# A change to a kernel

A Trainium2 kernel in raw Bass. Each change is traced through the code before it is run; then its result is given, and at the end why.

## The inputs

From the reference program:

~~~python
kernel_name = 'mk_conv_attn_hybrid_d2_conv_nhwc256_r2_bd814d'
~~~

The reference program's inputs, by name, type and shape:

~~~text
x: float32 [4, 32, 32, 128]
L0_conv_Wq: float32 [128, 128]
L0_conv_Wk: float32 [128, 128]
L0_conv_Wv: float32 [128, 128]
L0_conv_w_lr: float32 [128]
L0_conv_w_forget: float32 [128]
L0_conv_w_eta: float32 [128]
L0_conv_w1_0: float32 [128, 256]
L0_conv_w2_0: float32 [256, 128]
L0_conv_w1_1: float32 [128, 256]
L0_conv_w2_1: float32 [256, 128]
L1_attn_Wt: float32 [128, 32]
L1_attn_Wx: float32 [128, 32]
L1_attn_bh: float32 [32]
L1_attn_Wa: float32 [32, 1]
L1_attn_ba: float32 [1]
L1_ffn_Wr: float32 [128, 8]
L1_ffn_br: float32 [8]
L1_ffn_ln_g: float32 [8, 128]
L1_ffn_ln_b: float32 [8, 128]
L1_ffn_W1: float32 [8, 128, 512]
L1_ffn_b1: float32 [8, 512]
L1_ffn_W2: float32 [8, 512, 128]
L1_ffn_b2: float32 [8, 128]
~~~

## The kernel

This version passes the check below. Parts that the changes do not touch are left out, as marked.

~~~python
from contextlib import ExitStack
import concourse.bass as bass
from concourse import mybir
F32 = mybir.dt.float32
ALU = mybir.AluOpType
ACT = mybir.ActivationFunctionType
AX = mybir.AxisListType
B, T, C, D = 4, 32, 32, 128
S = T * C
NT = B * S // 128
DE = 256
NC_E = DE // 128
U = 32
WIN = 32
E = 8
H = 512
MAX_LR = 0.1
GELU_C = 0.7978845608028654
GELU_A = 0.044715
C_ID, C_MEAN, C_GRP, C_BAND, C_EDGE, C_RANK, C_SEL = 0, 128, 256, 384, 544, 800, 808
C_ALL = C_SEL + 512
PARAMS = ("21", "11", "10", "20")
def prepare(nc, st, sb, inp, consts):
    sem = lambda name: st.enter_context(nc.semaphore(name))
    NP = 3 * D + 3
    with ExitStack() as ctx:
        xs = ctx.enter_context(nc.sbuf_tensor("xs", [128, T, 128], F32))
        xf = ctx.enter_context(nc.sbuf_tensor("xf", [128, T, B, C], F32))
        xg = ctx.enter_context(nc.sbuf_tensor("xg", [128, T, B, C], F32))
        proj = ctx.enter_context(nc.sbuf_tensor("proj", [128, T, NP], F32))
        wcat = ctx.enter_context(nc.sbuf_tensor("wcat", [128, NP], F32))
        bst = ctx.enter_context(nc.sbuf_tensor("bst", [128, B, 2, 6], F32))
        mv = ctx.enter_context(nc.sbuf_tensor("mv", [128, B, 2], F32))
        me = ctx.enter_context(nc.sbuf_tensor("me", [128, B, 2], F32))
        ge = ctx.enter_context(nc.sbuf_tensor("ge", [128, B, 2], F32))
        gvar = ctx.enter_context(nc.sbuf_tensor("gvar", [128, B], F32))
        gsd = ctx.enter_context(nc.sbuf_tensor("gsd", [128, B], F32))
        grs = ctx.enter_context(nc.sbuf_tensor("grs", [128, B], F32))
        gneg = ctx.enter_context(nc.sbuf_tensor("gneg", [128, B], F32))
        ss = ctx.enter_context(nc.sbuf_tensor("ss", [128, T, 2], F32))
        sn = ctx.enter_context(nc.sbuf_tensor("sn", [128, T, 2], F32))
        sig = ctx.enter_context(nc.sbuf_tensor("sig", [128, 3, T], F32))
        ps = [ctx.enter_context(nc.psum_tensor(f"pp{i}", [128, 512], F32)) for i in range(8)]
        load_x, load_c, load_w, load_p = sem("load_x"), sem("load_c"), sem("load_w"), sem("load_p")
# ... lines 45 to 51 left out
        with nc.Block() as block:
            @block.sync
            def _(sp):
                xv = inp["x"].rearrange("b t c d -> b c t d")
                for b in range(B):
                    sp.dma_start(xs[32 * b:32 * b + 32, :, :], xv[b]).then_inc(load_x, 16)
                sp.dma_start(sb["cst"][:, :], consts).then_inc(load_c, 16)
                sp.dma_start(sb["x1"][:, :, :], inp["x"].rearrange("b t c d -> (b t c) d").rearrange("(n p) d -> p n d", p=128)).then_inc(sb["load_xb"], 16)
            @block.scalar
            def _(act):
                for a, k in ((0, "L0_conv_Wq"), (128, "L0_conv_Wk"), (256, "L0_conv_Wv")):
                    act.dma_start(wcat[:, a:a + 128], inp[k]).then_inc(load_w, 16)
                for i, k in enumerate(("L0_conv_w_lr", "L0_conv_w_forget", "L0_conv_w_eta")):
                    act.dma_start(wcat[:, 384 + i:385 + i], inp[k].rearrange("(d a) -> d a", a=1)).then_inc(load_w, 16)
                for k, src in (("10", "L0_conv_w1_0"), ("11", "L0_conv_w1_1")):
                    act.dma_start(sb["first" + k][:, :], inp[src]).then_inc(load_p, 16)
                for k, src in (("20", "L0_conv_w2_0"), ("21", "L0_conv_w2_1")):
                    act.dma_start(sb["first" + k][:, :].rearrange("p (h d) -> p h d", h=2),
                                  inp[src].rearrange("(h p) d -> p h d", p=128)).then_inc(load_p, 16)
                for g in range(T // 4):
                    act.wait_ge(xt_done, g + 1)
                    nc.scalar.copy(xf[:, 4 * g:4 * g + 4, :, :].rearrange("p t b c -> p (t b c)"), ps[g % 4][:, :]).then_inc(xf_ready, 1)
                act.wait_ge(gn_chain, 5)
                nc.scalar.activation(gsd[:, :], gvar[:, :], ACT.Sqrt).then_inc(gn_sqrt, 1)
                for t in range(T):
                    act.wait_ge(proj_done, t + 1)
                    nc.scalar.copy(proj[:, t, :], ps[t % 4][:, 0:NP]).then_inc(proj_ready, 1)
                act.wait_ge(proj_ready, T)
                nc.scalar.activation(xs[:, :, :], proj[:, :, 0:128], ACT.Square).then_inc(sq_ready, 1)
                act.wait_ge(xg_ready, B)
                nc.scalar.activation(xf[:, :, :, :].rearrange("p t b c -> p t (b c)"), proj[:, :, 128:256], ACT.Square).then_inc(sq_ready, 1)
                act.wait_ge(nrm_chain, 1)
                nc.scalar.activation(sn[:, :, :], ss[:, :, :], ACT.Sqrt).then_inc(nrm_sqrt, 1)
                nc.scalar.activation(sig[:, :, :], proj[:, :, 384:387].rearrange("p t g -> p g t"), ACT.Sigmoid).then_inc(sig_ready, 1)
                for g in range(T // 4):
                    act.wait_ge(qk_turned, 2 * g + 2)
                    nc.scalar.copy(sb["kf"][:, 4 * g:4 * g + 4, :].rearrange("p t n -> p (t n)"), ps[4 + g % 2][:, :]).then_inc(qk_ready, 1)
                act.wait_ge(load_p, 16 * 4)
            @block.tensor
            def _(pe):
                cst = sb["cst"]
                ident = cst[:, C_ID:C_ID + 128]
                pe.wait_ge(load_c, 16)
                pe.wait_ge(load_x, 64)
                for t in range(T):
                    if t % 4 == 0 and t >= 16:
                        pe.wait_ge(xf_ready, t // 4 - 3)
                    i = nc.tensor.transpose(ps[(t // 4) % 4][:, 128 * (t % 4):128 * (t % 4) + 128], xs[:, t, :], ident)
                    if t % 4 == 3:
                        i.then_inc(xt_done, 1)
                pe.wait_ge(gn_chain, 3)
                pe.wait_ge(xf_ready, T // 4)
                nc.tensor.matmul(ps[7][:, 0:2 * B], cst[:, C_GRP:C_GRP + 128],
                                 me[:, :, :].rearrange("p b s -> p (b s)"), start=True, stop=True).then_inc(gn_sum, 1)
                pe.wait_ge(xg_ready, B)
                pe.wait_ge(load_w, 16 * 6)
                for t in range(T):
                    if t >= 4:
                        pe.wait_ge(proj_ready, t - 3)
                    nc.tensor.matmul(ps[t % 4][:, 0:NP], xg[:, t, :, :].rearrange("p b c -> p (b c)"), wcat[:, :],
                                     start=True, stop=True).then_inc(proj_done, 1)
                pe.wait_ge(sig_ready, 1)
                for b in range(B):
                    nc.tensor.matmul(ps[6][:, 64 * b:64 * b + 64], cst[:, C_SEL + 128 * b:C_SEL + 128 * b + 128],
                                     sig[:, 1:3, :].rearrange("p g t -> p (g t)"), start=True, stop=True)
                nc.tensor.matmul(ps[6][:, 256:256 + T], cst[:, C_MEAN:C_MEAN + 128], sig[:, 0, :],
                                 start=True, stop=True).then_inc(gate_done, 1)
                pe.wait_ge(qk_normed, 1)
                for g in range(T // 4):
                    if g >= 2:
                        pe.wait_ge(qk_ready, g - 1)
                    for j in range(2):
                        if g >= 2:
                            pe.wait_ge(q_copied, g - 1)
                        for i in range(4):
                            t = 4 * g + i
                            src = proj[:, t, 0:128] if j == 0 else sb["ktok"][:, t, :]
                            m = nc.tensor.transpose(ps[(0 if j == 0 else 4) + g % 2][:, 128 * i:128 * i + 128], src, ident)
                        m.then_inc(qk_turned, 1)
            @block.vector
            def _(dve):
# ... lines 133 to 170 left out
                dve.wait_ge(nrm_sqrt, 1)
                nc.vector.tensor_scalar(sn[:, :, :], sn[:, :, :], 1e-12, None, ALU.max).then_inc(nrm_chain, 1)
                dve.wait_ge(nrm_chain, 2)
                nc.vector.reciprocal(sn[:, :, :], sn[:, :, :]).then_inc(nrm_chain, 1)
# ... lines 175 to 180 left out
                for b in range(B):
                    nc.vector.tensor_copy(sb["coef"][:, :, b], gates[:, b, 1, :])
                    nc.vector.tensor_scalar(sb["coef"][:, :, 4 + b], gates[:, b, 0, :], -1.0, 1.0, ALU.mult, ALU.add)
                nc.vector.tensor_scalar(sb["coef"][:, :, 8], ps[6][:, 256:256 + T], -MAX_LR * 2.0 / (C * D), None, ALU.mult).then_inc(coef_ready, 1)
                dve.wait_ge(coef_ready, 1)
                nc.vector.tensor_tensor(sb["vs"][:, :, :], proj[:, :, 256:384], sb["coef"][:, :, 8:9].to_broadcast([128, T, 128]), ALU.mult)
# ... lines 187 to 190 left out
def learn(nc, st, sb):
    sem = lambda name: st.enter_context(nc.semaphore(name))
    with ExitStack() as ctx:
        def buf(name, shape):
            return ctx.enter_context(nc.sbuf_tensor("l_" + name, shape, F32))
        W = {k: sb["w" + k] for k in PARAMS}
        M = {k: buf("m" + k, [128, B, 256]) for k in PARAMS}
        WT = {k: buf("wt" + k, [128, B, 256]) for k in ("21", "11", "20")}
        Q = {k: buf("q" + k, [128, B, 256]) for k in ("21", "11", "20")}
# ... lines 200 to 208 left out
        def bank(name, n=1):
            return ctx.enter_context(nc.psum_tensor("lp_" + name, [128, 512 * n], F32))
        ps_a, ps_b, ps_h, ps_t = bank("a"), bank("b"), bank("h"), bank("t")
# ... lines 212 to 224 left out
        w_ready = {k: sem("l_w" + k) for k in PARAMS}
# ... lines 226 to 231 left out
        def grad_bank(b):
            return ps_g[b // 2][:, 512 * (b % 2):512 * (b % 2) + 256]
        def rows(b):
            return slice(32 * b, 32 * b + 32)
        def step_of(t, k):
            return sb[k][:, bass.ds(t, 1), :].rearrange("p a n -> p (a n)")
        with nc.Block() as block:
            @block.gpsimd
            def _(pool):
                def update(t, k, n, q):
                    for h in range(2):
                        pool.wait_ge(mom_ready, t * 16 + 16 + 4 * (n - 1) + 2 * h + 2)
                        pool.wait_ge(kept, t * 3 + q)
                        b = slice(2 * h, 2 * h + 2)
                        nc.gpsimd.tensor_tensor(W[k][:, b, :], Q[k][:, b, :], M[k][:, b, :], ALU.add).then_inc(w_ready[k], 1)
                nc.gpsimd.tensor_copy(kt[:, :], sb["kf"][:, 0, :]).then_inc(kt_in, 1)
                with pool.Fori(0, T) as t:
                    pool.wait_ge(mm_done, t * 7 + A0)
                    nc.gpsimd.tensor_copy(kt[:, :], sb["kf"][:, bass.ds(t + 1, 1), :].rearrange("p a n -> p (a n)")).then_inc(kt_in, 1)
                    update(t, "21", G21, 1)
                    update(t, "11", G11, 2)
                    update(t, "20", G20, 3)
# ... lines 254 to 479 left out
def read_out(nc, st, sb, inp):
    sem = lambda name: st.enter_context(nc.semaphore(name))
    with ExitStack() as ctx:
        def buf(name, shape):
            return ctx.enter_context(nc.sbuf_tensor("r_" + name, shape, F32))
# ... lines 485 to 489 left out
        ps_a0, ps_a1 = (ctx.enter_context(nc.psum_tensor("rp_a" + n, [128, 1024], F32)) for n in "01")
        ps_h, ps_z, ps_x = (ctx.enter_context(nc.psum_tensor("rp_" + n, [128, 512], F32)) for n in "hzx")
# ... lines 492 to 494 left out
        a0_done, h_done, a1_done, z_done, x_done = (sem("r_" + n) for n in ("a0", "h", "a1", "z", "x"))
        g0_ready, g1_ready, h_ready, z_ready = (sem("r_" + n) for n in ("g0r", "g1r", "hr", "zr"))
        x1_ready, st_ready, mv_ready = sem("r_x1"), sem("r_st"), sem("r_mv")
        N = B * S // 512
        order = ("10", "20", "11", "21")
        def q(n):
            return sb["qf"][:, n // 2, 16 * (n % 2):16 * (n % 2) + 16, :].rearrange("p t c -> p (t c)")
        with nc.Block() as block:
            @block.scalar
            def _(act):
                for k in range(N + 2):
                    if k < N:
                        act.wait_ge(a0_done, k + 1)
                        if k >= 2:
                            act.wait_ge(h_done, k - 1)
                        nc.scalar.activation(g0[k % 2][:, :], ps_a0[:, :], ACT.Gelu_apprx_tanh).then_inc(g0_ready, 1)
                    if k >= 2:
                        n = k - 2
                        act.wait_ge(a1_done, n + 1)
                        if n >= 2:
                            act.wait_ge(z_done, n - 1)
                        nc.scalar.activation(g1[n % 2][:, :], ps_a1[:, :], ACT.Gelu_apprx_tanh).then_inc(g1_ready, 1)
            @block.tensor
            def _(pe):
                ident = sb["cst"][:, C_ID:C_ID + 128]
                for i, k, p in ((2, "20", ps_z), (4, "21", ps_x)):
                    pe.wait_ge(wf_ready, i)
                    for h in range(2):
                        m = nc.tensor.transpose(p[:, 128 * h:128 * h + 128], wm[k][:, 128 * h:128 * h + 128], ident)
                    m.then_inc(wm_turned, 1)
                for k in range(N + 4):
                    if k < N:
                        pe.wait_ge(wf_ready, 1)
                        if k >= 1:
                            pe.wait_ge(g0_ready, k)
                        for h in range(2):
                            i = nc.tensor.matmul(ps_a0[:, 512 * h:512 * h + 512], wf["10"][:, 128 * h:128 * h + 128], q(k),
                                                 start=True, stop=True)
                        i.then_inc(a0_done, 1)
                    if 1 <= k <= N:
                        n = k - 1
                        pe.wait_ge(wt_copied, 1)
                        pe.wait_ge(g0_ready, n + 1)
                        if n >= 1:
                            pe.wait_ge(h_ready, n)
                        for h in range(2):
                            i = nc.tensor.matmul(ps_h[:, :], wf["20"][:, 128 * h:128 * h + 128], g0[n % 2][:, 512 * h:512 * h + 512],
                                                 start=h == 0, stop=h == 1)
                        i.then_inc(h_done, 1)
                    if 2 <= k <= N + 1:
                        n = k - 2
                        pe.wait_ge(wf_ready, 3)
                        pe.wait_ge(h_ready, n + 1)
                        if n >= 1:
                            pe.wait_ge(g1_ready, n)
                        for h in range(2):
                            i = nc.tensor.matmul(ps_a1[:, 512 * h:512 * h + 512], wf["11"][:, 128 * h:128 * h + 128], h1[n % 4][:, :],
                                                 start=True, stop=True)
                        i.then_inc(a1_done, 1)
                    if 3 <= k <= N + 2:
                        n = k - 3
                        pe.wait_ge(wt_copied, 2)
                        pe.wait_ge(g1_ready, n + 1)
                        if n >= 1:
                            pe.wait_ge(z_ready, n)
                        for h in range(2):
                            i = nc.tensor.matmul(ps_z[:, :], wf["21"][:, 128 * h:128 * h + 128], g1[n % 2][:, 512 * h:512 * h + 512],
                                                 start=h == 0, stop=h == 1)
                        i.then_inc(z_done, 1)
                    if 4 <= k:
                        n = k - 4
                        pe.wait_ge(z_ready, n + 1)
                        if n >= 1:
                            pe.wait_ge(x1_ready, n)
                        for i in range(4):
                            m = nc.tensor.transpose(ps_x[:, 128 * i:128 * i + 128], z[n % 2][:, 128 * i:128 * i + 128], ident)
                        m.then_inc(x_done, 1)
            @block.vector
            def _(dve):
                for i, k in enumerate(order):
                    w = wm.get(k, wf[k])
                    nc.vector.tensor_reduce(w[:, :], sb["w" + k][:, :, :].rearrange("p b n -> p n b"), AX.X, ALU.add).then_inc(wf_sum, 1)
                    dve.wait_ge(wf_sum, i + 1)
                    nc.vector.tensor_scalar(w[:, :], w[:, :], 1.0 / B, None, ALU.mult).then_inc(wf_ready, 1)
                    if k in wm:
                        dve.wait_ge(wm_turned, 1 if k == "20" else 2)
                        nc.vector.tensor_copy(wf[k][:, :], ps_z[:, 0:256] if k == "20" else ps_x[:, 0:256]).then_inc(wt_copied, 1)
                for k in range(1, N + 5):
                    if k <= N:
                        n = k - 1
                        dve.wait_ge(h_done, n + 1)
                        if n >= 4:
                            dve.wait_ge(a1_done, n - 3)
                            dve.wait_ge(z_ready, n - 3)
                        nc.vector.tensor_tensor(h1[n % 4][:, :], ps_h[:, :], q(n), ALU.add).then_inc(h_ready, 1)
                    if 3 <= k <= N + 2:
                        n = k - 3
                        dve.wait_ge(z_done, n + 1)
                        dve.wait_ge(h_ready, n + 1)
                        if n >= 2:
                            dve.wait_ge(x_done, n - 1)
                        nc.vector.tensor_tensor(z[n % 2][:, :], ps_z[:, :], h1[n % 4][:, :], ALU.add).then_inc(z_ready, 1)
                    if 4 <= k <= N + 3:
                        n = k - 4
                        dve.wait_ge(x_done, n + 1)
                        dve.wait_ge(sb["load_xb"], 16)
                        x1 = sb["x1"][:, 4 * n:4 * n + 4, :].rearrange("p t f -> p (t f)")
                        nc.vector.tensor_tensor(x1, ps_x[:, :], x1, ALU.add).then_inc(x1_ready, 1)
                    if 5 <= k:
                        n = k - 5
                        dve.wait_ge(x1_ready, n + 1)
                        for i in range(4):
                            m = nc.vector.bn_stats(bst[:, 4 * n + i, :], sb["x1"][:, 4 * n + i, :])
                        m.then_inc(st_ready, 1)
                        dve.wait_ge(st_ready, n + 1)
                        for i in range(4):
                            m = nc.vector.bn_aggr(sb["mv"][:, 4 * n + i, :], bst[:, 4 * n + i, :])
                        m.then_inc(mv_ready, 1)
def attend(nc, st, sb, inp):
    sem = lambda name: st.enter_context(nc.semaphore(name))
    HALF = WIN // 2
    QL, QN = WIN - 1, (WIN - 1) + S + WIN
    R = 6
    SPAN = S + WIN
    NTB = S // 128
    with ExitStack() as ctx:
        def buf(name, shape):
            return ctx.enter_context(nc.sbuf_tensor("t_" + name, shape, F32))
# ... lines 623 to 628 left out
        hs = [buf(f"h{i}", [128, SPAN]) for i in range(R)]
# ... lines 630 to 636 left out
        ps = [ctx.enter_context(nc.psum_tensor(f"tp{i}", [128, 512], F32)) for i in range(6)]
        ps_e = ctx.enter_context(nc.psum_tensor("tp_e", [128, 1024], F32))
# ... lines 639 to 651 left out
        def on_pool(j):
            return j % 3 == 2
        def nth(j):
            return sum(on_pool(i) == on_pool(j) for i in range(j + 1))
# ... lines 656 to 664 left out
        with nc.Block() as block:
            @block.sync
            def _(sp):
                sp.dma_start(wt[:, :], inp["L1_attn_Wt"]).then_inc(load, 16)
                sp.dma_start(wx[:, :], inp["L1_attn_Wx"]).then_inc(load, 16)
                for b in range(B):
                    sp.dma_start(bh[32 * b:32 * b + 32, :], inp["L1_attn_bh"].rearrange("(u a) -> u a", a=1)).then_inc(load, 16)
                sp.dma_start(ba[:, :], inp["L1_attn_ba"].partition_broadcast(128)).then_inc(load, 16)
                sp.wait_ge(wa_clear, 1)
                for b in range(B):
                    sp.dma_start(wa[32 * b:32 * b + 32, b:b + 1], inp["L1_attn_Wa"]).then_inc(load_wa, 16)
                sp.wait_ge(cleared, 2)
                for b in range(B):
                    sp.wait_ge(xl_ready, 8 * b + 8)
                    sp.dma_start(xsh[HALF:128, b, 0:NTB, :], xl[0:128 - HALF, 8 * b:8 * b + 8, :]).then_inc(shifted, 16)
                    sp.dma_start(xsh[0:HALF, b, 1:NTB + 1, :], xl[128 - HALF:128, 8 * b:8 * b + 8, :]).then_inc(shifted, 16)
            @block.gpsimd
            def _(pool):
                nc.gpsimd.memset(wa[:, :], 0.0).then_inc(wa_clear, 1)
                nc.gpsimd.memset(xsh[:, :, 0, :], 0.0).then_inc(cleared, 1)
                nc.gpsimd.memset(xsh[:, :, NTB, :], 0.0).then_inc(cleared, 1)
                nc.gpsimd.memset(qp[:, :], 0.0).then_inc(cleared, 1)
                nc.gpsimd.memset(kp[:, :], 0.0).then_inc(cleared, 1)
                pool.wait_ge(qk_ready, 2)
                for j in range(WIN):
                    if on_pool(j):
                        add(nc.gpsimd, pool, j)
            @block.scalar
            def _(act):
                act.wait_ge(ve, 1)
                nc.scalar.activation(std[:, :], std[:, :], ACT.Sqrt).then_inc(std_ready, 1)
                for g in range(NT // 4):
                    act.wait_ge(xl_turned, g + 1)
                    nc.scalar.copy(xlf[:, 512 * g:512 * g + 512], ps[g % 2][:, :]).then_inc(xlf_ready, 1)
                act.wait_ge(cleared, 4)
                act.wait_ge(load, 16 * 7)
                for h in range(2):
                    act.wait_ge(qk_done, 2 * h + 1)
                    nc.scalar.activation(qp[:, QL + 512 * h:QL + 512 * h + 512], ps[2 + h][:, :], ACT.Identity, bias=bh[:, 0:1])
                    act.wait_ge(qk_done, 2 * h + 2)
                    nc.scalar.copy(kp[:, HALF + 512 * h:HALF + 512 * h + 512], ps[4 + h][:, :]).then_inc(qk_ready, 1)
                for j in range(WIN):
                    act.wait_ge(sum_ready[on_pool(j)], nth(j))
                    t0 = -starts(j)[1]
                    nc.scalar.activation(hs[j % R][:, t0:t0 + S], hs[j % R][:, t0:t0 + S], ACT.Tanh).then_inc(tanh_ready, 1)
                act.wait_ge(soft, 3)
                nc.scalar.activation(e[:, :, :, :], e[:, :, :, :], ACT.Exp).then_inc(exp_ready, 1)
                for n in range(NTB):
                    act.wait_ge(at_done, n + 1)
                    if n >= 2:
                        act.wait_ge(v_done, n - 1)
                    nc.scalar.copy(at1[n % 2][:, :], ps[n % 2][:, :])
                    nc.scalar.copy(at2[n % 2][:, :], ps[2 + n % 2][0:32, :]).then_inc(at_ready, 1)
            @block.tensor
            def _(pe):
                ident = sb["cst"][:, C_ID:C_ID + 128]
                for g in range(NT // 4):
                    pe.wait_ge(xl_ready, 4 * g + 4)
                    if g >= 2:
                        pe.wait_ge(xlf_ready, g - 1)
                    for i in range(4):
                        m = nc.tensor.transpose(ps[g % 2][:, 128 * i:128 * i + 128], xl[:, 4 * g + i, :], ident)
                    m.then_inc(xl_turned, 1)
                pe.wait_ge(load, 16 * 7)
                pe.wait_ge(xlf_ready, NT // 4)
                for h in range(2):
                    for w, o in ((wt, 2), (wx, 4)):
                        for b in range(B):
                            m = nc.tensor.matmul(ps[o + h][32 * b:32 * b + 32, :], w[:, :], xlf[:, 1024 * b + 512 * h:1024 * b + 512 * h + 512],
                                                 start=True, stop=True)
                        m.then_inc(qk_done, 1)
                pe.wait_ge(load_wa, 16 * B)
                for j in range(WIN):
                    pe.wait_ge(tanh_ready, j + 1)
                    t0 = -starts(j)[1]
                    jj = (j + HALF) % WIN
                    for n in range(NTB):
                        m = nc.tensor.matmul(ps_e[:, 128 * n + jj:128 * n + jj + 3 * WIN + 1:WIN], hs[j % R][:, t0 + 128 * n:t0 + 128 * n + 128],
                                             wa[:, :], start=True, stop=True)
                    m.then_inc(e_done, 1)
                pe.wait_ge(shifted, 16 * 2 * B)
                pe.wait_ge(qk_ready, 2)
                for k in range(NTB + 1):
                    if k < NTB:
                        n = k
                        pe.wait_ge(am_ready, n + 1)
                        if n >= 2:
                            pe.wait_ge(at_ready, n - 1)
                        for b in range(B):
                            nc.tensor.transpose(ps[n % 2][:, 128 * b:128 * b + 128], am[n % 2][:, b, 0:128], ident)
                        for b in range(B):
                            m = nc.tensor.transpose(ps[2 + n % 2][0:32, 128 * b:128 * b + 128], am[n % 2][:, b, 128:160], ident)
                        m.then_inc(at_done, 1)
                    if k >= 1:
                        n = k - 1
                        pe.wait_ge(at_ready, n + 1)
                        if n >= 2:
                            pe.wait_ge(x2_ready, n - 1)
                        for b in range(B):
                            nc.tensor.matmul(ps[4 + n % 2][:, 128 * b:128 * b + 128], at1[n % 2][:, 128 * b:128 * b + 128],
                                             xsh[:, b, n, :], start=True, stop=False)
                            m = nc.tensor.matmul(ps[4 + n % 2][:, 128 * b:128 * b + 128], at2[n % 2][:, 128 * b:128 * b + 128],
                                                 xsh[0:32, b, n + 1, :], start=False, stop=True)
                        m.then_inc(v_done, 1)
            @block.vector
            def _(dve):
                mv = sb["mv"]
                nc.vector.tensor_scalar(std[:, :], mv[:, :, 1], 1e-5, None, ALU.add).then_inc(ve, 1)
                dve.wait_ge(std_ready, 1)
                nc.vector.reciprocal(rstd[:, :], std[:, :]).then_inc(rstd_ready, 1)
                dve.wait_ge(rstd_ready, 1)
                for n in range(NT):
                    nc.vector.tensor_scalar(xl[:, n, :], sb["x1"][:, n, :], mv[:, n, 0:1], rstd[:, n:n + 1],
                                            ALU.subtract, ALU.mult).then_inc(xl_ready, 1)
                dve.wait_ge(qk_ready, 2)
                for j in range(WIN):
                    if not on_pool(j):
                        add(nc.vector, dve, j)
                dve.wait_ge(e_done, WIN)
                edge = sb["cst"][:, C_EDGE:C_EDGE + NTB * WIN].rearrange("p (n j) -> p n j", j=WIN)
                pe_ = ps_e[:, :].rearrange("p (n b j) -> p n b j", n=NTB, b=B)
                for b in range(B):
                    m = nc.vector.scalar_tensor_tensor(out=e[:, :, b, :], in0=pe_[:, :, b, :], scalar=ba[:, 0:1], in1=edge,
                                                       op0=ALU.add, op1=ALU.add)
                m.then_inc(soft, 1)
                dve.wait_ge(soft, 1)
                er = e[:, :, :, :].rearrange("p n b j -> p (n b) j")
                bc = mx[:, :].rearrange("p (n a) -> p n a", a=1).to_broadcast([128, NTB * B, WIN])
                nc.vector.tensor_reduce(mx[:, :], er, AX.X, ALU.max).then_inc(soft, 1)
                dve.wait_ge(soft, 2)
                nc.vector.tensor_tensor(er, er, bc, ALU.subtract).then_inc(soft, 1)
                dve.wait_ge(exp_ready, 1)
                nc.vector.tensor_reduce(mx[:, :], er, AX.X, ALU.add).then_inc(soft, 1)
                dve.wait_ge(soft, 4)
                nc.vector.reciprocal(mx[:, :], mx[:, :]).then_inc(soft, 1)
                dve.wait_ge(soft, 5)
                nc.vector.tensor_tensor(er, er, bc, ALU.mult).then_inc(soft, 1)
                dve.wait_ge(soft, 6)
                band = sb["cst"][:, C_BAND:C_BAND + 160].rearrange("p (r j) -> p r j", j=WIN)
                x1v = sb["x1"][:, :, :].rearrange("p (b n) f -> p b n f", b=B)
                for k in range(NTB + 2):
                    if k < NTB:
                        if k >= 2:
                            dve.wait_ge(at_done, k - 1)
                        for b in range(B):
                            m = nc.vector.tensor_tensor(am[k % 2][:, b, :].rearrange("p (r j) -> p r j", j=WIN),
                                                        e[:, k, b:b + 1, :].to_broadcast([128, 5, WIN]), band, ALU.mult)
                        m.then_inc(am_ready, 1)
                    if k >= 2:
                        n = k - 2
                        dve.wait_ge(v_done, n + 1)
                        nc.vector.tensor_tensor(x1v[:, :, n, :], ps[4 + n % 2][:, :].rearrange("p (b f) -> p b f", b=B),
                                                x1v[:, :, n, :], ALU.add).then_inc(x2_ready, 1)
                dve.wait_ge(x2_ready, NTB)
                for n in range(NT):
                    m = nc.vector.bn_stats(bst[:, n, :], sb["x1"][:, n, :])
                m.then_inc(st_ready, 1)
                dve.wait_ge(st_ready, 1)
                for n in range(NT):
                    m = nc.vector.bn_aggr(mv[:, n, :], bst[:, n, :])
                m.then_inc(mv_ready, 1)
def experts(nc, st, sb, inp, out):
    sem = lambda name: st.enter_context(nc.semaphore(name))
    NH = H // 128
    with ExitStack() as ctx:
        def buf(name, shape):
            return ctx.enter_context(nc.sbuf_tensor("f_" + name, shape, F32))
        std, r1, v2, s2, r12 = (buf(n, [128, NT]) for n in ("std", "r1", "v2", "s2", "r12"))
        xn = buf("xn", [128, 4, 128])
        xnf = buf("xnf", [128, NT * 128])
        wr, br = buf("wr", [128, E]), buf("br", [128, E])
        lg, key, sel, ex, lg2 = (buf(n, [128, NT, E]) for n in ("lg", "key", "sel", "ex", "lg2"))
        m1, mk = buf("m1", [128, NT]), buf("mk", [128, NT])
        wt8 = buf("wt8", [E, NT * 128])
        b2 = buf("b2", [E, 128])
        NROW = 2 * E + E * NH
        rowp, colp = buf("rowp", [NROW, 128]), buf("colp", [128, NROW])
        lng, lnb, b1t = colp[:, 0:E], colp[:, E:2 * E], colp[:, 2 * E:NROW].rearrange("p (e h) -> p e h", h=NH)
        w1 = [buf(f"w1{i}", [128, H]) for i in range(2)]
        w1g = [buf(f"w1g{i}", [128, H]) for i in range(2)]
        w2 = [buf(f"w2{i}", [128, NH, 128]) for i in range(2)]
        hb = [buf(f"hb{i}", [128, NH]) for i in range(2)]
        hh = [buf(f"hh{i}", [128, NH, 512]) for i in range(2)]
        ps_h = [ctx.enter_context(nc.psum_tensor(f"fp_h{i}", [128, 512], F32)) for i in range(4)]
        ps_y = [ctx.enter_context(nc.psum_tensor(f"fp_y{i}", [128, 512], F32)) for i in range(2)]
        ps_r, ps_b = (ctx.enter_context(nc.psum_tensor("fp_" + n, [128, 512], F32)) for n in "rb")
        load, load_w, stored = sem("f_load"), [sem("f_lw0"), sem("f_lw1")], sem("f_out")
        nrm, sq1 = sem("f_nrm"), sem("f_sq")
        xn_ready, xn_turned, xnf_ready = sem("f_xn"), sem("f_turn"), sem("f_xnf")
        lg_done, rt, ex_ready = sem("f_lg"), sem("f_rt"), sem("f_ex")
        wt_done, wt_ready, bt_done, bt_used = sem("f_wt"), sem("f_wtr"), sem("f_bt"), sem("f_btu")
        w_ready, hb_done, hb_ready = sem("f_w"), sem("f_hbd"), sem("f_hb")
        h_done, h_ready, y_done, y_used = sem("f_h"), sem("f_hr"), sem("f_y"), sem("f_yu")
        col_done, col_ready = sem("f_cold"), sem("f_col")
        NCH = S * B // 512
        NN = E * NCH
        with nc.Block() as block:
            @block.sync
            def _(sp):
                sp.dma_start(wr[:, :], inp["L1_ffn_Wr"]).then_inc(load, 16)
                sp.dma_start(br[:, :], inp["L1_ffn_br"].partition_broadcast(128)).then_inc(load, 16)
                sp.dma_start(b2[:, :], inp["L1_ffn_b2"]).then_inc(load, 16)
                sp.dma_start(rowp[0:E, :], inp["L1_ffn_ln_g"]).then_inc(load, 16)
                sp.dma_start(rowp[E:2 * E, :], inp["L1_ffn_ln_b"]).then_inc(load, 16)
                sp.dma_start(rowp[2 * E:NROW, :], inp["L1_ffn_b1"].rearrange("e (h p) -> (e h) p", p=128)).then_inc(load, 16)
                for e in range(E):
                    if e >= 2:
                        sp.wait_ge(y_done, NCH * (e - 1))
                    sp.dma_start(w1[e % 2][:, :], inp["L1_ffn_W1"][e]).then_inc(load_w[e % 2], 16)
                    sp.dma_start(w2[e % 2][:, :, :], inp["L1_ffn_W2"][e].rearrange("(h p) d -> p h d", p=128)).then_inc(load_w[e % 2], 16)
                ov = out.rearrange("b t c d -> (b t c) d").rearrange("(n p) d -> p n d", p=128)
                for n in range(NCH):
                    sp.wait_ge(y_used, 4 * (NN - NCH + n + 1))
                    sp.dma_start(ov[:, 4 * n:4 * n + 4, :], sb["x1"][:, 4 * n:4 * n + 4, :]).then_inc(stored, 16)
                sp.wait_ge(stored, 16 * NCH)
            @block.scalar
            def _(act):
                act.wait_ge(nrm, 1)
                nc.scalar.activation(std[:, :], std[:, :], ACT.Sqrt).then_inc(sq1, 1)
                act.wait_ge(nrm, 5)
                nc.scalar.activation(s2[:, :], v2[:, :], ACT.Sqrt).then_inc(sq1, 1)
                for g in range(NT // 4):
                    act.wait_ge(xn_turned, g + 1)
                    nc.scalar.copy(xnf[:, 512 * g:512 * g + 512], ps_y[g % 2][:, :]).then_inc(xnf_ready, 1)
                act.wait_ge(rt, 12)
                nc.scalar.activation(ex[:, :, :], ex[:, :, :], ACT.Exp).then_inc(ex_ready, 1)
                for g in range(NT // 4):
                    act.wait_ge(wt_done, g + 1)
                    nc.scalar.copy(wt8[:, 512 * g:512 * g + 512], ps_y[g % 2][0:E, :]).then_inc(wt_ready, 1)
                for n in range(NN):
                    e = n // NCH
                    act.wait_ge(hb_ready, e + 1)
                    if n >= 2:
                        act.wait_ge(y_done, n - 1)
                    for h in range(NH):
                        act.wait_ge(h_done, NH * n + h + 1)
                        nc.scalar.activation(hh[n % 2][:, h, :], ps_h[h][:, :], ACT.Gelu, bias=hb[e % 2][:, h:h + 1]).then_inc(h_ready, 1)
            @block.tensor
            def _(pe):
                ident = sb["cst"][:, C_ID:C_ID + 128]
                pe.wait_ge(load, 96)
                nc.tensor.transpose(ps_b[:, 0:NROW], rowp[:, :], ident[0:NROW, 0:NROW]).then_inc(col_done, 1)
                for g in range(NT // 4):
                    if g >= 2:
                        pe.wait_ge(xnf_ready, g - 1)
                    for i in range(4):
                        pe.wait_ge(xn_ready, 4 * g + i + 1)
                        m = nc.tensor.transpose(ps_y[g % 2][:, 128 * i:128 * i + 128], xn[:, i, :], ident)
                        m.then_inc(sb["xn_used"], 1) if i < 3 else m.then_inc(xn_turned, 1)
                pe.wait_ge(xnf_ready, NT // 4)
                pe.wait_ge(load, 96)
                for n in range(NT):
                    m = nc.tensor.matmul(ps_r[:, E * n:E * n + E], xnf[:, 128 * n:128 * n + 128], wr[:, :], start=True, stop=True)
                m.then_inc(lg_done, 1)
                pe.wait_ge(rt, 16)
                for g in range(NT // 4):
                    if g >= 2:
                        pe.wait_ge(wt_ready, g - 1)
                    for i in range(4):
                        m = nc.tensor.transpose(ps_y[g % 2][0:E, 128 * i:128 * i + 128], sel[:, 4 * g + i, :], ident)
                    m.then_inc(wt_done, 1)
                for g in range(NT // 4):
                    pe.wait_ge(wt_ready, g + 1)
                    if g >= 1:
                        pe.wait_ge(bt_used, g)
                    for i in range(4):
                        n = 4 * g + i
                        m = nc.tensor.matmul(ps_b[:, 128 * i:128 * i + 128], wt8[:, 128 * n:128 * n + 128], b2[:, :], start=True, stop=True)
                    m.then_inc(bt_done, 1)
                pe.wait_ge(bt_used, NT // 4)
                for k in range(NN + 1):
                    if k < NN:
                        n, e = k, k // NCH
                        pe.wait_ge(w_ready, e + 1)
                        if n % NCH == 0:
                            pe.wait_ge(col_ready, 1)
                            for h in range(NH):
                                m = nc.tensor.matmul(ps_r[:, h:h + 1], w1[e % 2][:, 128 * h:128 * h + 128], lnb[:, e:e + 1], start=True, stop=True)
                            m.then_inc(hb_done, 1)
                        for h in range(NH):
                            if n >= 1:
                                pe.wait_ge(h_ready, NH * (n - 1) + h + 1)
                            nc.tensor.matmul(ps_h[h][:, :], w1g[e % 2][:, 128 * h:128 * h + 128],
                                             xnf[:, 512 * (n % NCH):512 * (n % NCH) + 512], start=True, stop=True).then_inc(h_done, 1)
                    if k >= 1:
                        n, e = k - 1, (k - 1) // NCH
                        pe.wait_ge(h_ready, NH * (n + 1))
                        if n >= 2:
                            pe.wait_ge(y_used, 4 * (n - 1))
                        for i in range(4):
                            for h in range(NH):
                                m = nc.tensor.matmul(ps_y[n % 2][:, 128 * i:128 * i + 128], hh[n % 2][:, h, 128 * i:128 * i + 128],
                                                     w2[e % 2][:, h, :], start=h == 0, stop=h == NH - 1)
                        m.then_inc(y_done, 1)
            @block.vector
            def _(dve):
                mv = sb["mv"]
                nc.vector.tensor_scalar(std[:, :], mv[:, :, 1], 1e-5, None, ALU.add).then_inc(nrm, 1)
                dve.wait_ge(sq1, 1)
                nc.vector.reciprocal(r1[:, :], std[:, :]).then_inc(nrm, 1)
# ... lines 965 to 968 left out
                dve.wait_ge(nrm, 4)
                nc.vector.tensor_scalar(v2[:, :], v2[:, :], 1e-5, None, ALU.add).then_inc(nrm, 1)
                dve.wait_ge(sq1, 2)
                nc.vector.reciprocal(r12[:, :], s2[:, :]).then_inc(nrm, 1)
# ... lines 973 to 975 left out
                for n in range(NT):
                    if n >= 4:
                        g, i = (n - 4) // 4, (n - 4) % 4
                        if i < 3:
                            dve.wait_ge(sb["xn_used"], 3 * g + i + 1)
                        else:
                            dve.wait_ge(xn_turned, g + 1)
                    nc.vector.tensor_scalar(xn[:, n % 4, :], sb["x1"][:, n, :], mv[:, n, 0:1], r12[:, n:n + 1],
                                            ALU.subtract, ALU.mult).then_inc(xn_ready, 1)
                dve.wait_ge(col_done, 1)
                nc.vector.tensor_copy(colp[:, :], ps_b[:, 0:NROW]).then_inc(col_ready, 1)
                dve.wait_ge(col_ready, 1)
                step = [0]
                def link(i):
                    step[0] += 1
                    i.then_inc(rt, 1)
                    dve.wait_ge(rt, step[0])
                def per_tile(v):
                    return v.rearrange("p (n a) -> p n a", a=1).to_broadcast([128, NT, E])
                def per_expert(v):
                    return v.rearrange("p (a e) -> p a e", a=1).to_broadcast([128, NT, E])
# ... lines 997 to 1025 left out
                for g in range(NT // 4):
                    dve.wait_ge(bt_done, g + 1)
                    x = sb["x1"][:, 4 * g:4 * g + 4, :].rearrange("p n f -> p (n f)")
                    nc.vector.tensor_tensor(x, ps_b[:, :], x, ALU.add).then_inc(bt_used, 1)
                def prepare_w(e):
                    if e >= 2:
                        dve.wait_ge(y_done, NCH * (e - 1))
                    dve.wait_ge(load_w[e % 2], 32 * (e // 2 + 1))
                    nc.vector.tensor_scalar(w1g[e % 2][:, :], w1[e % 2][:, :], lng[:, e:e + 1], None, ALU.mult).then_inc(w_ready, 1)
                def prepare_b(e):
                    dve.wait_ge(hb_done, e + 1)
                    nc.vector.tensor_tensor(hb[e % 2][:, :], ps_r[:, 0:NH], b1t[:, e, :], ALU.add).then_inc(hb_ready, 1)
                prepare_w(0)
                prepare_b(0)
                for n in range(NN):
                    e = n // NCH
                    if n % NCH == 1 and e + 1 < E:
                        prepare_w(e + 1)
                    dve.wait_ge(y_done, n + 1)
                    if n >= NCH:
                        dve.wait_ge(y_used, 4 * (n - NCH + 1))
                    for i in range(4):
                        j = 4 * (n % NCH) + i
                        nc.vector.scalar_tensor_tensor(out=sb["x1"][:, j, :], in0=ps_y[n % 2][:, 128 * i:128 * i + 128],
                                                       scalar=sel[:, j, e:e + 1], in1=sb["x1"][:, j, :],
                                                       op0=ALU.mult, op1=ALU.add).then_inc(y_used, 1)
                    if n % NCH == NCH - 1 and e + 1 < E:
                        prepare_b(e + 1)
def build(nc, inp, consts, out, stop=None, dbg=None):
    with ExitStack() as st:
        sb = {}
        def alloc(name, shape, dt=F32, stack=st):
            sb[name] = stack.enter_context(nc.sbuf_tensor("s_" + name, shape, dt))
        alloc("cst", [128, C_ALL])
        alloc("x1", [128, NT, 128])
        alloc("mv", [128, NT, 2])
        sb["load_xb"] = st.enter_context(nc.semaphore("load_xb"))
# ... lines 1063 to 1090 left out
        sb["xn_used"] = st.enter_context(nc.semaphore("f_xnu"))
        sb["f_w2"] = st.enter_context(nc.semaphore("f_wsum"))
        experts(nc, st, sb, inp, out)
_INS = ['x', 'L0_conv_Wq', 'L0_conv_Wk', 'L0_conv_Wv', 'L0_conv_w_lr', 'L0_conv_w_forget', 'L0_conv_w_eta',
# ... lines 1095 to 1114 left out
def kernel(**inputs):
# ... lines 1116 to 1121 left out
    for name in _INS:
        a = _np.ascontiguousarray(inputs[name])
        arrays[f"in_{name}_dram"] = a
        aps[name] = nc.dram_tensor(f"in_{name}_dram", a.shape, _mybir.dt.from_np(a.dtype), kind="ExternalInput").ap()
    c = shape_constants()
    arrays["in_constants_dram"] = c
    consts = nc.dram_tensor("in_constants_dram", c.shape, _mybir.dt.float32, kind="ExternalInput").ap()
    out = nc.dram_tensor("out_0_dram", (B, T, C, D), _mybir.dt.float32, kind="ExternalOutput").ap()
# ... lines 1130 to 1133 left out
~~~

## The check

Each version is built for the chip and then run in the instruction-level simulator with its race detector on. The run must end, and the outputs must be finite and agree with the reference within bounds. A version can fail by a data race, a semaphore race, a deadlock, NaN or inf, wrong values, a read of memory that it has not written, or a refusal by the build. The simulator fills memory that was never written with NaN and refuses most reads of bytes that still belong to an earlier tile.

## Change 1, to the kernel above

~~~diff
--- before.py
+++ after.py
@@ -2,6 +2,7 @@
 import concourse.bass as bass
 from concourse import mybir
 F32 = mybir.dt.float32
+BF16 = mybir.dt.bfloat16
 ALU = mybir.AluOpType
 ACT = mybir.ActivationFunctionType
 AX = mybir.AxisListType
@@ -827,8 +828,10 @@
     sem = lambda name: st.enter_context(nc.semaphore(name))
     NH = H // 128
     with ExitStack() as ctx:
-        def buf(name, shape):
-            return ctx.enter_context(nc.sbuf_tensor("f_" + name, shape, F32))
+        def buf(name, shape, dt=F32):
+            return ctx.enter_context(nc.sbuf_tensor("f_" + name, shape, dt))
+        def split(name, shape):
+            return [buf(name + part, shape, BF16) for part in ("_hi", "_lo")]
         std, r1, v2, s2, r12 = (buf(n, [128, NT]) for n in ("std", "r1", "v2", "s2", "r12"))
         xn = buf("xn", [128, 4, 128])
         xnf = buf("xnf", [128, NT * 128])
@@ -842,12 +845,17 @@
         lng, lnb, b1t = colp[:, 0:E], colp[:, E:2 * E], colp[:, 2 * E:NROW].rearrange("p (e h) -> p e h", h=NH)
         w1 = [buf(f"w1{i}", [128, H]) for i in range(2)]
         w1g = [buf(f"w1g{i}", [128, H]) for i in range(2)]
+        w1s, w2s = [split(f"w1s{i}", [128, H]) for i in range(2)], [split(f"w2s{i}", [128, NH, 128]) for i in range(2)]
+        xs = split("xs", [128, NT * 128])
+        hs = [split(f"hs{i}", [128, NH, 512]) for i in range(2)]
         w2 = [buf(f"w2{i}", [128, NH, 128]) for i in range(2)]
         hb = [buf(f"hb{i}", [128, NH]) for i in range(2)]
         hh = [buf(f"hh{i}", [128, NH, 512]) for i in range(2)]
+        PRODUCTS = ((0, 0), (0, 1), (1, 0))
         ps_h = [ctx.enter_context(nc.psum_tensor(f"fp_h{i}", [128, 512], F32)) for i in range(4)]
         ps_y = [ctx.enter_context(nc.psum_tensor(f"fp_y{i}", [128, 512], F32)) for i in range(2)]
         ps_r, ps_b = (ctx.enter_context(nc.psum_tensor("fp_" + n, [128, 512], F32)) for n in "rb")
+        x_hi, x_lo, w_hi, w_lo, h_hi, h_lo = (sem("f_" + n) for n in ("xhi", "xlo", "whi", "wlo", "hhi", "hlo"))
         load, load_w, stored = sem("f_load"), [sem("f_lw0"), sem("f_lw1")], sem("f_out")
         nrm, sq1 = sem("f_nrm"), sem("f_sq")
         xn_ready, xn_turned, xnf_ready = sem("f_xn"), sem("f_turn"), sem("f_xnf")
@@ -869,7 +877,8 @@
                 sp.dma_start(rowp[2 * E:NROW, :], inp["L1_ffn_b1"].rearrange("e (h p) -> (e h) p", p=128)).then_inc(load, 16)
                 for e in range(E):
                     if e >= 2:
-                        sp.wait_ge(y_done, NCH * (e - 1))
+                        sp.wait_ge(w_lo, 2 * (e - 1))
+                        sp.wait_ge(hb_done, e - 1)
                     sp.dma_start(w1[e % 2][:, :], inp["L1_ffn_W1"][e]).then_inc(load_w[e % 2], 16)
                     sp.dma_start(w2[e % 2][:, :, :], inp["L1_ffn_W2"][e].rearrange("(h p) d -> p h d", p=128)).then_inc(load_w[e % 2], 16)
                 ov = out.rearrange("b t c d -> (b t c) d").rearrange("(n p) d -> p n d", p=128)
@@ -886,6 +895,8 @@
                 for g in range(NT // 4):
                     act.wait_ge(xn_turned, g + 1)
                     nc.scalar.copy(xnf[:, 512 * g:512 * g + 512], ps_y[g % 2][:, :]).then_inc(xnf_ready, 1)
+                    act.wait_ge(xnf_ready, g + 1)
+                    nc.scalar.copy(xs[0][:, 512 * g:512 * g + 512], xnf[:, 512 * g:512 * g + 512]).then_inc(x_hi, 1)
                 act.wait_ge(rt, 12)
                 nc.scalar.activation(ex[:, :, :], ex[:, :, :], ACT.Exp).then_inc(ex_ready, 1)
                 for g in range(NT // 4):
@@ -895,10 +906,28 @@
                     e = n // NCH
                     act.wait_ge(hb_ready, e + 1)
                     if n >= 2:
-                        act.wait_ge(y_done, n - 1)
+                        act.wait_ge(h_lo, 2 * (n - 1))
                     for h in range(NH):
                         act.wait_ge(h_done, NH * n + h + 1)
                         nc.scalar.activation(hh[n % 2][:, h, :], ps_h[h][:, :], ACT.Gelu, bias=hb[e % 2][:, h:h + 1]).then_inc(h_ready, 1)
+                    if n >= 2:
+                        act.wait_ge(y_done, n - 1)
+                    for a in range(2):
+                        act.wait_ge(h_ready, NH * n + 2 * a + 2)
+                        nc.scalar.copy(hs[n % 2][0][:, 2 * a:2 * a + 2, :], hh[n % 2][:, 2 * a:2 * a + 2, :]).then_inc(h_hi, 1)
+            @block.gpsimd
+            def _(pool):
+                for e in range(E):
+                    pool.wait_ge(w_ready, e + 1)
+                    pool.wait_ge(load_w[e % 2], 32 * (e // 2 + 1))
+                    if e >= 2:
+                        pool.wait_ge(y_done, NCH * (e - 1))
+                    for i, (w, ws) in enumerate(((w1g, w1s), (w2, w2s))):
+                        w, (hi, lo) = w[e % 2], ws[e % 2]
+                        w, hi, lo = (x[(slice(None),) * (2 + i)] for x in (w, hi, lo))
+                        nc.gpsimd.tensor_copy(hi, w).then_inc(w_hi, 1)
+                        pool.wait_ge(w_hi, 2 * e + i + 1)
+                        nc.gpsimd.tensor_tensor(lo, w, hi, ALU.subtract).then_inc(w_lo, 1)
             @block.tensor
             def _(pe):
                 ident = sb["cst"][:, C_ID:C_ID + 128]
@@ -935,26 +964,35 @@
                 for k in range(NN + 1):
                     if k < NN:
                         n, e = k, k // NCH
-                        pe.wait_ge(w_ready, e + 1)
                         if n % NCH == 0:
+                            pe.wait_ge(load_w[e % 2], 32 * (e // 2 + 1))
                             pe.wait_ge(col_ready, 1)
+                            if e >= 1:
+                                pe.wait_ge(hb_ready, e)
                             for h in range(NH):
                                 m = nc.tensor.matmul(ps_r[:, h:h + 1], w1[e % 2][:, 128 * h:128 * h + 128], lnb[:, e:e + 1], start=True, stop=True)
                             m.then_inc(hb_done, 1)
+                            pe.wait_ge(w_lo, 2 * e + 1)
+                        if e == 0:
+                            pe.wait_ge(x_lo, n + 1)
                         for h in range(NH):
                             if n >= 1:
                                 pe.wait_ge(h_ready, NH * (n - 1) + h + 1)
-                            nc.tensor.matmul(ps_h[h][:, :], w1g[e % 2][:, 128 * h:128 * h + 128],
-                                             xnf[:, 512 * (n % NCH):512 * (n % NCH) + 512], start=True, stop=True).then_inc(h_done, 1)
+                            for i, (a, c) in enumerate(PRODUCTS):
+                                m = nc.tensor.matmul(ps_h[h][:, :], w1s[e % 2][a][:, 128 * h:128 * h + 128],
+                                                     xs[c][:, 512 * (n % NCH):512 * (n % NCH) + 512], start=i == 0, stop=i == 2)
+                            m.then_inc(h_done, 1)
                     if k >= 1:
                         n, e = k - 1, (k - 1) // NCH
-                        pe.wait_ge(h_ready, NH * (n + 1))
+                        pe.wait_ge(w_lo, 2 * e + 2)
+                        pe.wait_ge(h_lo, 2 * (n + 1))
                         if n >= 2:
                             pe.wait_ge(y_used, 4 * (n - 1))
                         for i in range(4):
                             for h in range(NH):
-                                m = nc.tensor.matmul(ps_y[n % 2][:, 128 * i:128 * i + 128], hh[n % 2][:, h, 128 * i:128 * i + 128],
-                                                     w2[e % 2][:, h, :], start=h == 0, stop=h == NH - 1)
+                                for j, (a, c) in enumerate(PRODUCTS):
+                                    m = nc.tensor.matmul(ps_y[n % 2][:, 128 * i:128 * i + 128], hs[n % 2][a][:, h, 128 * i:128 * i + 128],
+                                                         w2s[e % 2][c][:, h, :], start=(h, j) == (0, 0), stop=(h, j) == (NH - 1, 2))
                         m.then_inc(y_done, 1)
             @block.vector
             def _(dve):
@@ -982,6 +1020,10 @@
                             dve.wait_ge(xn_turned, g + 1)
                     nc.vector.tensor_scalar(xn[:, n % 4, :], sb["x1"][:, n, :], mv[:, n, 0:1], r12[:, n:n + 1],
                                             ALU.subtract, ALU.mult).then_inc(xn_ready, 1)
+                for g in range(NT // 4):
+                    dve.wait_ge(x_hi, g + 1)
+                    nc.vector.tensor_tensor(xs[1][:, 512 * g:512 * g + 512], xnf[:, 512 * g:512 * g + 512],
+                                            xs[0][:, 512 * g:512 * g + 512], ALU.subtract).then_inc(x_lo, 1)
                 dve.wait_ge(col_done, 1)
                 nc.vector.tensor_copy(colp[:, :], ps_b[:, 0:NROW]).then_inc(col_ready, 1)
                 dve.wait_ge(col_ready, 1)
@@ -1029,15 +1071,26 @@
                     nc.vector.tensor_tensor(x, ps_b[:, :], x, ALU.add).then_inc(bt_used, 1)
                 def prepare_w(e):
                     if e >= 2:
-                        dve.wait_ge(y_done, NCH * (e - 1))
+                        dve.wait_ge(w_lo, 2 * (e - 1))
                     dve.wait_ge(load_w[e % 2], 32 * (e // 2 + 1))
                     nc.vector.tensor_scalar(w1g[e % 2][:, :], w1[e % 2][:, :], lng[:, e:e + 1], None, ALU.mult).then_inc(w_ready, 1)
                 def prepare_b(e):
                     dve.wait_ge(hb_done, e + 1)
                     nc.vector.tensor_tensor(hb[e % 2][:, :], ps_r[:, 0:NH], b1t[:, e, :], ALU.add).then_inc(hb_ready, 1)
                 prepare_w(0)
-                prepare_b(0)
-                for n in range(NN):
+                for k in range(NN + 1):
+                    if k % NCH == 0 and k < NN:
+                        prepare_b(k // NCH)
+                    if k < NN:
+                        if k >= 2:
+                            dve.wait_ge(y_done, k - 1)
+                        for a in range(2):
+                            dve.wait_ge(h_hi, 2 * k + a + 1)
+                            nc.vector.tensor_tensor(hs[k % 2][1][:, 2 * a:2 * a + 2, :], hh[k % 2][:, 2 * a:2 * a + 2, :],
+                                                    hs[k % 2][0][:, 2 * a:2 * a + 2, :], ALU.subtract).then_inc(h_lo, 1)
+                    if k == 0:
+                        continue
+                    n = k - 1
                     e = n // NCH
                     if n % NCH == 1 and e + 1 < E:
                         prepare_w(e + 1)
@@ -1049,8 +1102,6 @@
                         nc.vector.scalar_tensor_tensor(out=sb["x1"][:, j, :], in0=ps_y[n % 2][:, 128 * i:128 * i + 128],
                                                        scalar=sel[:, j, e:e + 1], in1=sb["x1"][:, j, :],
                                                        op0=ALU.mult, op1=ALU.add).then_inc(y_used, 1)
-                    if n % NCH == NCH - 1 and e + 1 < E:
-                        prepare_b(e + 1)
 def build(nc, inp, consts, out, stop=None, dbg=None):
     with ExitStack() as st:
         sb = {}
~~~

### Trace

1. The diff, in order.
 - Adds `BF16`. `buf` takes a dtype, and `split` makes a hi/lo bf16 pair.
 - New SBUF: `w1s`, `w2s`, `hs` (two slots each) and `xs`. New table `PRODUCTS`. Six new semaphores: x_hi, x_lo, w_hi, w_lo, h_hi, h_lo.
 - SP: the refill of `w1`/`w2` waits w_lo and hb_done in place of y_done.
 - ACT: copies `xnf` to `xs[0]`; reuse of `hh` is guarded by h_lo; copies `hh` to `hs[..][0]`.
 - GpSimd: new block that splits `w1g` and `w2`.
 - PE: load_w, hb_ready, w_lo and x_lo waits; three bf16 products per former matmul.
 - DVE: writes `xs[1]`; `prepare_w` waits w_lo; the main loop is skewed by one trip and makes `hs[..][1]`; `prepare_b` moves.

2. Constants and space. NT=32, NCH=1024·4/512=8, NN=64, NH=4. Per partition, w1s is 2·2·512·2=4 KiB, w2s 4 KiB, xs 2·4096·2=16 KiB, hs 2·2·2048·2=16 KiB, so 40 KiB is added. The printed expert buffers (xnf 16, hh 16, wt8 16, w1/w1g/w2 12, the routing tiles 5, xn 2) with x1 16 and cst about 5 come to roughly 90 KiB. About 130 KiB in sum lies far under the roughly 208 KiB usable. Lines 1063 to 1090 are left out, so what else lives is not shown. The new tensor and semaphore names repeat no printed name. PSUM is unchanged at 8 banks.

3. Operand legality. GpSimd touches only `w1g`, `w2`, `w1s`, `w2s`, all SBUF. The index `(slice(None),) * (2 + i)` gives 2 dims for w1g and 3 for w2, matching their shapes. Both matmul operands are bf16 and output goes to fp32 PSUM. The DVE subtracts read fp32 and bf16 and write bf16 in SBUF, so the narrow-PSUM-write warning does not arise. All start at partition 0, so the quadrant rule is untouched.

4. `xs`. Does ACT read `xnf` before its own write lands? `act.wait_ge(xnf_ready, g + 1)` closes that. DVE waits x_hi g+1 and writes xs[1]. PE in expert 0 waits x_lo n+1: trip 0 waits 1, trip 7 waits 8, and chunk n is exactly group n. Later experts reuse all eight. x_lo implies x_hi through DVE's wait. Is there a cycle, with DVE waiting for x_hi=8 before col work? PE sends col_done before the transposes, and the transposes need only xn_ready and xnf_ready; DVE has already issued all 32 xn tiles. ACT reaches `rt` 12 only after x_hi=8. No cycle.

5. Weight refill. SP for e=2 waits w_lo 2 and hb_done 1. w_lo 2 means GpSimd finished both subtractions of expert 0, hence its reads of w2; it had waited w_ready 1, so DVE's read of `w1[0]` is finished as well. hb_done 1 covers PE's lnb matmuls, PE's only remaining read of w1. For e=7: w_lo 12 and hb_done 6, both expert 5. Could a refill increment meet an older load_w wait? PE, DVE and GpSimd each pass their load_w wait before the increments SP waits on. Each wait asks for the full 32 per pair of DMAs, as the Trainium skill's DMA page requires of a completion count. This holds.

6. GpSimd. The Trainium skill says on its GPSIMD page that consecutive Pool instructions are no barrier between cores; here the copy increments w_hi and `pool.wait_ge(w_hi, 2 * e + i + 1)` stands before the subtract: 1, 2 for e=0, and 15, 16 for e=7. For overwriting w1s/w2s[e%2], e=2 waits y_done 8: y of n=0..7 is complete, and the h matmuls of n=7 were issued before y of 7. The skill's TensorE page says matmuls complete in program order. DVE's overwrite of `w1g[e%2]` waits w_lo 2(e-1), after GpSimd read it.

7. PE reads of weights. The removed `w_ready` wait raises a question: who orders w1 for the lnb matmul? The new load_w wait does. The products at n=8e wait w_lo 2e+1 (first lo of expert e, with its hi), and the y products wait 2e+2. The right halves are covered.

8. `ps_r` and `hb`. The lnb matmul of e≥1 overwrites ps_r[:,0:4] after hb_ready e, so after DVE's read for e-1. For e=0 the router logits are behind `rt` 16; lines 997 to 1025, holding that reader, are left out. DVE writes hb[e%2] at k=8e; it has waited h_hi through n=8e-1, and ACT issued those copies after its own h_ready waits, so activations of expert e-2 are finished.

9. `hh` and `hs`. ACT at n=2 waits h_lo 2: both halves of n=0 subtracted, which follow h_hi of n=0, so both readers of hh[0] are done. At n=63 it waits 124=2·62, trip 61. The copy a waits h_ready 4n+2a+2: n=0 gives 2, 4; n=63 gives 254, 256. Writing hs[n%2][0] waits y_done n-1, which is y of n-2, the earlier user. DVE's lo write waits y_done k-1 likewise, and h_hi 2k+a+1. PE's y waits h_lo 2(n+1), both halves of both parts.

10. PSUM groups. ps_h[h] starts at product 0 and stops at 2; its prior content is evicted by h_ready 4(n-1)+h+1. In ps_y, each i-slice runs 12 matmuls, start only at (0,0), stop at (3,2), and finishes before the next slice starts. The PSUM page says a later `first_mm` clears the bank's bits; earlier slices are already complete, so their data stay. Reuse waits y_used 4(n-1), and n=0,1 follow the wt_ready waits.

11. Could the skewed loop deadlock? At k=0 DVE runs prepare_b(0) after prepare_w(0); PE's lnb matmul needs load_w and col_ready only, so hb_done 1 arrives. GpSimd then gives w_lo 1, PE runs h(0), ACT activates, DVE makes lo(0). At k=1, lo(1) needs h(1), which PE issues before y(0). At k=2, lo(2) needs y_done 1 and h(2); PE's y(0) needs h_lo 2, already sent. Boundary k=8: prepare_b(1) waits hb_done 2; PE at k=8 needs hb_ready 1 and load_w, before its y(7). Then w_lo 3 needs w_ready 2, issued at DVE k=2. For e=2, prepare_w(2) comes at k=10 and GpSimd waits y_done 8, made at PE k=8; PE needs w_lo 5 only at k=16. The last trip k=64 skips prepare_b and lo, and consumes y(63); PE's k=64 makes it. No cycle.

12. Values. hi·hi, hi·lo and lo·hi are summed in fp32, dropping only lo·lo, about 2^-16 relative. Routing and the bias term stay fp32. The pairing is consistent: a indexes the stationary, c the moving, with w1s/xs and hs/w2s.

13. Weighing: no fault was found. The riskiest new access is the DMA refill of w1/w2, now released earlier; `sp.wait_ge(w_lo, 2 * (e - 1))` with `sp.wait_ge(hb_done, e - 1)` covers all three readers. What remains is unseen allocation and builder rules. The forecast is a pass.

Verdict before the run: it passes the check (chance of passing: 88 in 100).

### Result

The version passed the check.

## Why change 1 passed

A near version deadlocked:

~~~text
DeadlockException: Deadlock detected!
simulate(): machine quiescent with 36 timeline(s) still parked — deadlock:
  core 0 I-2508: parked on SemWait { wait: SyncWait { sync_type: semaphore, id: 202, ant_name: Some("f_wlo"), wait_mode: sem_ge_imm, wait_value: Some(6), wait_reg: None }, receive_overhead_ns: 0 }
  core 0 I-2714: parked on SemWait { wait: SyncWait { sync_type: semaphore, id: 223, ant_name: Some("f_hb"), wait_mode: sem_ge_imm, wait_value: Some(2), wait_reg: None }, receive_overhead_ns: 4 }
[cut]
~~~

From that version to this one:

~~~diff
--- before.py
+++ after.py
@@ -1079,6 +1079,7 @@
                     nc.vector.tensor_tensor(hb[e % 2][:, :], ps_r[:, 0:NH], b1t[:, e, :], ALU.add).then_inc(hb_ready, 1)
                 prepare_w(0)
-                prepare_b(0)
                 for k in range(NN + 1):
+                    if k % NCH == 0 and k < NN:
+                        prepare_b(k // NCH)
                     if k < NN:
                         if k >= 2:
@@ -1102,6 +1103,4 @@
                                                        scalar=sel[:, j, e:e + 1], in1=sb["x1"][:, j, :],
                                                        op0=ALU.mult, op1=ALU.add).then_inc(y_used, 1)
-                    if n % NCH == NCH - 1 and e + 1 < E:
-                        prepare_b(e + 1)
 def build(nc, inp, consts, out, stop=None, dbg=None):
     with ExitStack() as st:
~~~

The place easiest to break is the start of each new expert in DVE's skewed loop.

At k=8, DVE makes the low half of chunk 8 by waiting `h_hi` for 2·8+0+1=17. ACT sends that only after its chunk-8 activations, and those stand behind `act.wait_ge(hb_ready, e + 1)`, which is 2. The second `hb_ready` comes from `prepare_b(1)`, on DVE itself. The code therefore requires `prepare_b(1)` to precede the wait for 17, and `prepare_b(k // NCH)` at the head of the trip does so. Its own wait, `hb_done` 2, is met by PE at k=8 from `load_w` and `hb_ready` 1, so no cycle forms.

The near version called `prepare_b(e + 1)` at the end of the trip with n=7, which is again k=8 but after the `h_hi` wait. DVE then waited on ACT and ACT on DVE. The message prints the ACT side: I-2714 is parked on `f_hb` for 2. I-2508, on `f_wlo` for 6, is likely SP before loading expert 4: `prepare_w(2)` comes at k=10, so `w_lo` stays at 4. The printed part of the message does not show DVE's wait; it follows from the code.

On a chip. No chip run of this version is shown, and a pass in the simulator leaves that open.

The trace in hindsight. The forecast was right. Step 11 decided it: it ran the k=8 boundary with `prepare_b(1)` and found no cycle. It did not follow ACT's wait for `hb_ready` 2 to DVE's wait for `h_hi` 17, which is the edge that makes the call's position matter, and step 13 named the weight refill as the riskiest access instead.

Step 12 is false in "dropping only lo·lo": `xs[1]`, `hs[..][1]` and the low weights are themselves bf16, so the remainder rounded away when lo is written is lost too.

Steps 2 and 8 left unseen allocation and the logits' reader open; the pass settles the allocation, since the version was built, and the logits' reader for the simulator only.

To carry over. When a loop is skewed so that one engine both supplies a per-group operand and consumes a result computed from it, check at the first trip of each new group that the supply is issued before the wait for that result.
